# A change to a kernel

A Trainium2 kernel in raw Bass. Each change is traced through the code before it is run; then its result is given, and at the end why.

## The inputs

From the reference program:

~~~python
kernel_name = 'mk_seq_postln_d2_jaxref_r8_9a7290'
~~~

The reference program's inputs, by name, type and shape:

~~~text
L0_attn_hidden_states: float32 [8, 512, 128]
L0_attn_Wq: float32 [128, 1024]
L0_attn_Wk: float32 [128, 1024]
L0_attn_Wv: float32 [128, 1024]
L0_attn_Wo: float32 [1024, 128]
L0_attn_rel_bias_table: float32 [32, 16]
L0_ffn_gate_W: float32 [128, 8]
L0_ffn_gate_b: float32 [8]
L0_ffn_W1: float32 [8, 128, 256]
L0_ffn_b1: float32 [8, 256]
L0_ffn_W2: float32 [8, 256, 128]
L0_ffn_b2: float32 [8, 128]
L0_ffn_ln_gamma: float32 [128]
L0_ffn_ln_beta: float32 [128]
L1_attn_qkv_w: float32 [128, 384]
L1_attn_qkv_b: float32 [384]
L1_attn_qn_scale: float32 [8]
L1_attn_qn_bias: float32 [8]
L1_attn_kn_scale: float32 [8]
L1_attn_kn_bias: float32 [8]
L1_attn_ttt_gate: float32 [128, 512]
L1_attn_ttt_val: float32 [128, 512]
L1_attn_ttt_proj: float32 [512, 128]
L1_attn_proj_w: float32 [128, 128]
L1_attn_proj_b: float32 [128]
L1_ffn_norm_weight: float32 [128]
L1_ffn_router_weight: float32 [16, 128]
L1_ffn_router_bias: float32 [16]
L1_ffn_fc1_weight: float32 [16, 512, 128]
L1_ffn_fc1_bias: float32 [16, 512]
L1_ffn_fc2_weight: float32 [16, 128, 512]
L1_ffn_fc2_bias: float32 [16, 128]
~~~

## The kernel

This version passes the check below. Parts that the changes do not touch are left out, as marked.

~~~python
from contextlib import ExitStack
import math
import numpy as np
import concourse.bass as bass
from concourse import mybir
from concourse.alu_op_type import AluOpType as ALU
F32 = mybir.dt.float32
F32R = mybir.dt.float32r
FP16 = mybir.dt.float16
BF16 = mybir.dt.bfloat16
I32 = mybir.dt.int32
U32 = mybir.dt.uint32
ACT = mybir.ActivationFunctionType
AX = mybir.AxisListType
P = 128
D = 128
BATCH, SEQ = 8, 512
N_TOK = BATCH * SEQ
TILES = N_TOK // P
CHUNKS = N_TOK // 512
HEADS, D_KV = 16, 64
BUCKETS, MAX_DIST = 32, 128
# ... lines 23 to 25 left out
    half, exact = BUCKETS // 2, BUCKETS // 4
# ... lines 27 to 33 left out
class Core:
# ... lines 35 to 38 left out
    def sem(self, name):
        self.n += 1
        self.semaphores.append(self.nc.alloc_semaphore(f"{name}_{self.n}"))
        return self.semaphores[-1]
# ... lines 43 to 46 left out
    def sb(self, stack, name, shape, dt=F32):
        self.n += 1
        return stack.enter_context(self.nc.sbuf_tensor(f"{name}_{self.n}", shape, dt))
    def ps(self, stack, name, shape, dt=F32):
        self.n += 1
        return stack.enter_context(self.nc.psum_tensor(f"{name}_{self.n}", shape, dt))
BIAS_W = SEQ + (SEQ // P - 1) * P
PASSES = ((0, 0), (0, 1), (1, 0))
def attention(core, ins, keep):
    nc = core.nc
    x, ident, wo, bias = (keep[k] for k in ("x", "ident", "wo", "bias"))
# ... lines 58 to 61 left out
    PAIRS = HEADS // 2
# ... lines 63 to 68 left out
    with ExitStack() as st:
# ... lines 70 to 79 left out
        table, line = core.sb(st, "table", [BUCKETS, HEADS]), core.sb(st, "line", [HEADS, 2 * SEQ])
        spare = [flat(prob[1][a][:, :, :]) for a in range(2)]
        whole = [spare[i // 2][:, i % 2 * 2 * SEQ:(i % 2 + 1) * 2 * SEQ] for i in range(3)]
# ... lines 83 to 94 left out
        w_in = [core.sem(f"w_in{i}") for i in range(3)]
# ... lines 96 to 274 left out
        def _(act):
# ... lines 276 to 287 left out
            def copy_values(p):
                if is_pair(p):
# ... lines 290 to 292 left out
                    first = p % 2 * 2
# ... lines 294 to 355 left out
        def _(dve):
# ... lines 357 to 367 left out
            def rest_of_values(p):
                if is_pair(p):
                    dve.wait_ge(val_hi, p + 1)
                    first = p % 2 * 2
# ... lines 372 to 374 left out
            def score(p, i, a):
                if is_pair(p):
# ... lines 377 to 384 left out
                    first = i * P
# ... lines 386 to 444 left out
class Norms:
    GROUPS, G = 4, TILES // 4
    def __init__(self, core, st, scales=1, ends=None):
# ... lines 448 to 450 left out
        self.sums, self.apart, self.spread, self.square, self.var, self.shift = (col(n) for n in ("sums", "apart", "spread", "square", "var", "shift"))
        self.std, self.inv = (core.sb(st, "norm_" + n, [P, scales, TILES]) for n in ("std", "inv"))
        self.eps, self.warm = core.sb(st, "norm_eps", [P, 2]), core.sb(st, "norm_warm", [P, 1])
# ... lines 454 to 456 left out
    def of(self, g):
        return slice(self.ends[g - 1] if g else 0, self.ends[g])
# ... lines 459 to 461 left out
    def moments(self, dve, g, k):
        of, raw = self.of(g), self.raw
# ... lines 464 to 492 left out
def steps(eng, step, total, lag, peel, period=2):
# ... lines 494 to 503 left out
def flat(ap):
    return ap.rearrange("p a b -> p (a b)")
# ... lines 506 to 509 left out
    hot, top, gb, w1, b1_rows, ident = (keep[k] for k in ("hot", "top", "gb", "w1", "b1_rows", "ident"))
# ... lines 511 to 538 left out
            def then(instruction):
                done[0] += 1
                instruction.then_inc(did, 1)
                dve.wait_ge(did, done[0])
# ... lines 543 to 559 left out
def places_0(core, keep):
    nc = core.nc
    hot, top, source, expert, home = (keep[k] for k in ("hot", "top", "source", "expert", "home"))
    R, K = 2, SLOT_TILES
    with ExitStack() as st:
        ones, before = core.sb(st, "ones", [P, P]), core.sb(st, "before", [P, P])
        lane, tile_no = core.sb(st, "lane", [P, P]), core.sb(st, "tile_no", [P, K])
        token_tile, token_line, pair = core.sb(st, "token_tile", [P, TILES]), core.sb(st, "token_line", [P, 1]), core.sb(st, "pair", [P, TILES, 2])
        carry_t, carry_e = core.sb(st, "carry_t", [P, R * E_0, TILES]), core.sb(st, "carry_e", [P, R, E_0])
        total, run, slot = (core.sb(st, n, [P, R * E_0, TILES]) for n in ("total", "run", "slot"))
# ... lines 570 to 581 left out
        ones_ready, const_ready, counted, did, low_ready, sq_ready, in_lane_ready, what_ready, looked_up, paired, pair_out = (core.sem(n) for n in names)
# ... lines 583 to 632 left out
            def then(instruction):
                nonlocal n
                n += 1
                instruction.then_inc(did, 1)
                dve.wait_ge(did, n)
# ... lines 638 to 682 left out
def experts_0(core, keep, i):
    nc = core.nc
    w1, w2, b2, ident = (keep[k] for k in ("w1", "w2", "b2", "ident"))
    source, expert = keep["source"], keep["expert"]
    table, result = (keep["x_rows"], keep["mid_rows"]) if i == 0 else (keep["mid_rows"], keep["last_rows"])
    IN_W, OUT_W = table.shape[1], result.shape[1]
    X_AT, WEIGHT_AT, SUM_AT = (0, D, D) if i == 0 else (D, 2 * D, 0)
    F, ROW_RING, X_RING, W_RING = H_0 // P, 4, 8, 3
    with ExitStack() as st:
        ring = lambda name, shape, k, dt=F32: [core.sb(st, f"{name}{j}", shape, dt) for j in range(k)]
# ... lines 693 to 699 left out
        gathered, sent = [core.sem(f"gathered{j}") for j in range(X_RING)], [core.sem(f"sent{j}") for j in range(ROW_RING)]
# ... lines 701 to 709 left out
        def _(pool):
            if i == 0:
                pool.wait_ge(keep["x_out"], 64)
            for n in range(SLOT_TILES):
# ... lines 714 to 716 left out
                pool.indirect_dma_start(out=xg[r][:, :], out_offset=None, in_=table,
                                        in_offset=bass.IndirectOffsetOnAxis(ap=source[:, i, n:n + 1], axis=0)).then_inc(gathered[r], 16)
# ... lines 719 to 822 left out
TTT_HEADS, HD = 16, 8
# ... lines 824 to 826 left out
    keep["gate"], keep["val"], keep["projT"] = (core.sb(st, n, [P, HID]) for n in ("gate", "valw", "projT"))
# ... lines 828 to 832 left out
def finish_and_project(core, ins, keep, gamma, beta):
    nc = core.nc
    x, ident, qk, v, ones, turned = (keep[k] for k in ("x", "ident", "qk", "v", "ones", "k_parts"))
    ALL_W, ALL_B, V_AT, HEADS_2 = 5 * D, 8 * D, 4 * D, 2 * TTT_HEADS
    with ExitStack() as st:
# ... lines 838 to 843 left out
        scale, shift = core.sb(st, "scale", [P, 2 * D]), keep["shift"]
# ... lines 845 to 850 left out
        G, GROUPS = inner.G, inner.GROUPS
# ... lines 852 to 860 left out
        of = inner.of
# ... lines 862 to 877 left out
        def _(pool):
            def fetch(g):
                for t in range(g * G, (g + 1) * G):
                    pool.indirect_dma_start(out=f[:, t, :], out_offset=None, in_=keep["last_rows"],
                                            in_offset=bass.IndirectOffsetOnAxis(ap=keep["home"][:, t:t + 1], axis=0)).then_inc(fetched[t // 4], 16)
# ... lines 883 to 889 left out
            for i, wide in enumerate((scale, shift, scale, shift)):
                half = wide[:, (i // 2) * D:(i // 2 + 1) * D].rearrange("p (h d) -> p h d", d=HD)
# ... lines 892 to 896 left out
        def _(pe):
# ... lines 898 to 904 left out
            def project(p):
                c, pair = p // 2, (2 * p, 2 * p + 1)
# ... lines 907 to 1038 left out
        def _(dve):
# ... lines 1040 to 1043 left out
            def spread(norms, g):
# ... lines 1045 to 1128 left out
def enter_ffn_0(core, ins, keep, gamma, beta):
    nc = core.nc
    x, xT, ident = keep["x"], keep["xT"], keep["ident"]
    w1, w2, b2, gw, gb, g_in, w_in, x_out = (keep[k] for k in ("w1", "w2", "b2", "gw", "gb", "g_in", "w_in", "x_out"))
    LAST = Norms.GROUPS - 1
    with ExitStack() as st:
        norms = Norms(core, st)
# ... lines 1136 to 1138 left out
        by_act, by_dve, turn_done, even_copied, odd_copied = (core.sem(n) for n in ("by_act", "by_dve", "turn_done", "even_copied", "odd_copied"))
        block = st.enter_context(nc.Block())
        G = norms.G
# ... lines 1142 to 1229 left out
def ffn_0(core, ins, keep):
    nc = core.nc
    keep["x_rows"] = nc.dram_tensor("x_rows", [N_TOK, D + 2], F32, kind="Internal").ap()
    keep["mid_rows"] = nc.dram_tensor("mid_rows", [SLOT_TILES * P, 2 * D + 1], F32, kind="Internal").ap()
    keep["last_rows"] = nc.dram_tensor("last_rows", [SLOT_TILES * P, D], F32, kind="Internal").ap()
# ... lines 1235 to 1242 left out
        keep["w_in"], keep["x_out"] = w_in, x_out = core.sem("w_in"), core.sem("x_out")
# ... lines 1244 to 1256 left out
def ttt_grads(core, keep, grad_ps):
    nc = core.nc
    qk, v, kT, ident = (keep[k] for k in ("qk", "v", "k_parts", "ident"))
    wp = keep["proj"]
    dwg_ps, dwv_ps, dwp_ps = grad_ps
    RING = 4
    with ExitStack() as st:
        sb = lambda name, shape: [core.sb(st, f"{name}{i}", shape) for i in range(2)]
        parts = lambda name, shape: [core.sb(st, f"{name}_{half}", shape, F32R) for half in ("hi", "lo")]
        two_parts = lambda name, shape: [parts(f"{name}{i}", shape) for i in range(2)]
        ks, ks_parts = sb("ks", [P, D]), two_parts("ks", [P, D])
# ... lines 1268 to 1319 left out
        def _(pe):
# ... lines 1321 to 1325 left out
            whole = lambda two: [half[:, :] for half in two]
# ... lines 1327 to 1453 left out
def newton_schulz(core, keep, grad_ps):
    nc = core.nc
    ident, ones = keep["ident"], keep["ones"]
    gate, val, projT, proj = (keep[k] for k in ("gate", "val", "projT", "proj"))
# ... lines 1458 to 1460 left out
    with ExitStack() as st:
        Xs = [[core.sb(st, f"X{m}_{r}", [P, HID]) for m in range(M)] for r in range(3)]
        X = Xs[0]
        XT = [core.sb(st, f"XT{m}", [P, HC, P]) for m in range(M)]
        sq = core.sb(st, "sq", [P, HID])
        part, norm, inv = core.sb(st, "part", [P, M]), core.sb(st, "norm", [P, M]), core.sb(st, "inv", [P, M])
        A, A2, BA, B, B2, T, T2, G = (([core.sb(st, f"{n}{m}", [P, P]) for m in range(M)])
                                      for n in ("A", "A2", "BA", "B", "B2", "T", "T2", "G"))
# ... lines 1469 to 1482 left out
        first = [X[0][:, :], X[1][:, :], flat(XT[2][:, :, :])]
        second = [flat(XT[0][:, :, :]), flat(XT[1][:, :, :]), X[2][:, :]]
        PAIRS = 2
# ... lines 1486 to 1606 left out
E_1, F_1 = 16, 512
FC = F_1 // P
SEG = P // E_1
CAP = N_TOK // E_1
HALVES = CAP // P
RING, W_RING = 4, 4
ROW_W = D + E_1
ACC_W = D
def output_and_route(core, ins, keep):
    nc = core.nc
    x, qT, wpT, xT, rows, by_expert, ident = (keep[k] for k in ("x", "q_parts", "projT", "xT", "rows", "by_expert", "ident"))
    qk, q_shift = keep["qk"], keep["shift_columns"][:, 0:1]
    with ExitStack() as st:
        pw, pb = core.sb(st, "proj_w", [P, D]), core.sb(st, "proj_b", [P, D])
        wpp = core.sb(st, "wpp", [P, HC, D])
        wg, wv = ([core.sb(st, f"o{n}_{half}", [P, HID], F32R) for half in ("hi", "lo")] for n in ("wg", "wv"))
# ... lines 1623 to 1625 left out
        norms = Norms(core, st, 2, [8, 16, 24, 28, 32])
# ... lines 1627 to 1643 left out
        G, LAST = norms.G, CHUNKS - 1
# ... lines 1645 to 1763 left out
        def _(act):
# ... lines 1765 to 1782 left out
            def copy_chunk(c):
                act.wait_ge(turn_done, c + 1)
                act.copy(xT[:, c * SEQ:(c + 1) * SEQ], flat(turn_ps[:, :, :])).then_inc(xT_ready, 1)
# ... lines 1786 to 1789 left out
            for whole, (hi, _) in trained:
                act.copy(hi[:, :], whole[:, :]).then_inc(w_hi, 1)
            for n in range(CHUNKS):
# ... lines 1793 to 1799 left out
                if n == 0:
                    act.wait_ge(fused, 1)
                    act.copy(flat(wpp[:, :, :]), flat(o_ps[:, :, :])).then_inc(fuse_copied, 1)
                    act.wait_ge(rw_turned, 1)
                    act.copy(rwT[:, :], logit_ps[:, 0, :]).then_inc(rw_copied, 1)
# ... lines 1805 to 1831 left out
        def _(dve):
            def gate(n, c):
                i, b = HC * n + c, c % 2
                dve.wait_ge(sg_ready, i + 1)
                if i >= 2:
                    dve.wait_ge(h_ready, i - 1)
# ... lines 1838 to 1841 left out
                dve.tensor_tensor(hT[n % 2][:, c, :], v_ps[b][:, :], s[b][:, :], ALU.mult).then_inc(h_ready, 1)
# ... lines 1843 to 1851 left out
            def spread(g):
                for k in range(5):
                    norms.moments(dve, g, k)
            def settle(g):
                norms.moments(dve, g, 6)
                norms.moments(dve, g, 7)
                dve.tensor_tensor(ratio[:, norms.of(g)], norms.inv[:, 1, norms.of(g)], norms.std[:, 0, norms.of(g)], ALU.mult).then_inc(ratio_ready, 1)
# ... lines 1859 to 1863 left out
            def apply(t):
                dve.tensor_scalar(x[:, t, :], x[:, t, :], norms.inv[:, 0, t:t + 1], norms.shift[:, t:t + 1], ALU.mult, ALU.add).then_inc(by_dve, 1)
            def row(c):
                dve.wait_ge(ratio_ready, group_of(c) + 1)
                for t in range(4 * c, 4 * c + 4):
                    if t < TILES - 2:
                        dve.wait_ge(by_act, t + 1)
                    else:
                        dve.wait_ge(by_dve, t - TILES + 3)
                    dve.scalar_tensor_tensor(rows[:, t, 0:D], x[:, t, :], ratio[:, t:t + 1], nw[:, :], ALU.mult, ALU.mult).then_inc(row_ready, 1)
            rest_of_q(0)
            for k, (whole, (hi, lo)) in enumerate(trained):
                dve.wait_ge(w_hi, k + 1)
                dve.tensor_tensor(lo[:, :], whole[:, :], hi[:, :].bitcast(F32), ALU.subtract).then_inc(w_lo, 1)
# ... lines 1878 to 1906 left out
            def then(instruction):
                done[0] += 1
                instruction.then_inc(did, 1)
                dve.wait_ge(did, done[0])
            over = lambda v: v[:, :].unsqueeze(2).to_broadcast([P, TILES, E_1])
            dve.wait_ge(logits_done, 1)
            then(dve.tensor_reduce(m[:, :], logit_ps[:, :, :], AX.X, ALU.max))
            then(dve.tensor_tensor(w[:, :, :], logit_ps[:, :, :], over(m), ALU.subtract))
            dve.wait_ge(exp_done, 1)
            then(dve.tensor_reduce(m[:, :], w[:, :, :], AX.X, ALU.add))
            then(dve.reciprocal(r[:, :], m[:, :]))
            then(dve.tensor_tensor(rows[:, :, D:ROW_W], w[:, :, :], over(r), ALU.mult))
def ttt_layer(core, ins, keep):
    for _ in range(TTT_STEPS):
        with ExitStack() as ph:
            grad_ps = (core.ps(ph, "dwg_ps", [P, HID]), core.ps(ph, "dwv_ps", [P, HID]), core.ps(ph, "dwp_ps", [P, HC, D]))
            ttt_grads(core, keep, grad_ps)
# ... lines 1924 to 1936 stand in the diff
        diff, same, before = i32("diff", [P, P]), core.sb(st, "same", [P, P]), core.sb(st, "before", [P, P])
        same_r = core.sb(st, "same_r", [P, P], F32R)
        junk = core.sb(st, "junk", [P, SEQ])
# ... lines 1940 to 1942 left out
        sum_ps = core.ps(st, "sum_ps", [P, 4])
        consts, same_ready, counted, summed, did = (core.sem(n) for n in ("consts", "same_ready", "counted", "summed", "did"))
        rows, b1_all, b2_all = (keep[k] for k in ("rows", "b1_all", "b2_all"))
# ... lines 1946 to 1953 stand in the diff
                sp.dma_start(b1_rows[:, :], ins["L1_ffn_fc1_bias"].rearrange("e (c p) -> (e c) p", p=P)).then_inc(b1_in, 16)
                sp.dma_start(keep["rows_dram"].rearrange("(t p) w -> p t w", p=P), rows[:, :, :]).then_inc(rows_out, 16)
                for e in range(W_RING):
                    sp.dma_start(keep["ew1"][e][:, :, :], ins["L1_ffn_fc1_weight"][e, :, :].rearrange("(c p) d -> p c d", p=P)).then_inc(w_in[e], 16)
                    sp.dma_start(keep["ew2"][e][:, :], ins["L1_ffn_fc2_weight"][e, :, :]).then_inc(w_in[e], 16)
                sp.dma_start(b2_all[:, :], ins["L1_ffn_fc2_bias"].rearrange("e d -> (e d)").partition_broadcast(P)).then_inc(b2_in, 16)
            @block.scalar
# ... lines 1961 to 1966 stand in the diff
                pool.memset(zero[:, :], 0.0).then_inc(zeroed, 1)
                pool.wait_ge(zeroed, 1)
                pool.dma_start(keep["acc_dram"].rearrange("(t p) w -> p t w", p=P),
                               zero[:, :].unsqueeze(1).to_broadcast([P, TILES, ACC_W])).then_inc(acc_cleared, 16)
            @block.vector
            def _(dve):
                n = 0
                def then(instruction):
                    nonlocal n
                    n += 1
                    instruction.then_inc(did, 1)
                    dve.wait_ge(did, n)
# ... lines 1979 to 1991 left out
                for bit in range(BITS - 1, -1, -1):
                    count_from(trial[:, :].bitcast(F32))
                    if bit < BITS - 1:
# ... lines 1995 to 1997 left out
                    dve.wait_ge(summed, BITS - bit + 1)
                    then(dve.tensor_scalar(flip[:, :], sum_ps[:, 0:1], float(CAP), float(1 << bit), ALU.is_ge, ALU.mult))
# ... lines 2000 to 2002 left out
            @block.tensor
            def _(pe):
                for r in range(BITS + 1):
# ... lines 2006 to 2023 stand in the diff
        whole = [core.sb(st, f"whole{g}", [P, 16, 8]) for g in range(2)]
        found = [core.sb(st, f"found{g}", [P, 16, 8]) for g in range(2)]
# ... lines 2026 to 2039 stand in the diff
                               pattern=[[1, P]], channel_multiplier=-1).then_inc(before_ready, 1)
            pool.memset(ones[:, :], 1.0).then_inc(ones_ready, 1)
# ... lines 2042 to 2054 stand in the diff
            def then(instruction):
                nonlocal n
                n += 1
                instruction.then_inc(sel_did, 1)
                dve.wait_ge(sel_did, n)
            t = fixed[:, :].bitcast(F32)
            then(dve.tensor_scalar(above[:, :], by_expert[:, :], t, 0.0, ALU.is_gt, ALU.add, accum_out=totals[:, 0:1]))
            then(dve.tensor_scalar(level[:, :], by_expert[:, :], t, 0.0, ALU.is_equal, ALU.add, accum_out=totals[:, 1:2]))
            dve.wait_ge(ones_ready, 1)
            then(dve.tensor_tensor_scan(run[:, :], ones[:, :], level[:, :], 0.0, ALU.mult, ALU.add))
# ... lines 2065 to 2076 stand in the diff
                                   slot_ps[:, :, :].rearrange("p c (s e) -> p c s e", e=E_1), -1.0, None, ALU.add))
# ... lines 2078 to 2103 stand in the diff
            then_mask(dve.scalar_tensor_tensor(p_col[:, :], p_e[:, :], 2.0, p_hi[:, :], ALU.mult, ALU.add))
            then_mask(dve.tensor_tensor(pair[:, :], p_col[:, :], nums[:, :], ALU.is_equal))
# ... lines 2106 to 2162 stand in the diff
        x_ps = [core.ps(st, f"x_ps{i}", [P, CAP]) for i in range(2)]
        y_ps = [core.ps(st, f"y_ps{i}", [P, HALVES, D]) for i in range(2)]
        names = ("w_turned", "w1_ready", "w2_ready", "gate_ready", "x_turned", "x_ready", "h_done", "h_ready",
# ... lines 2166 to 2172 stand in the diff
        BY_ACT = LAST * G + G // 2
        acc = core.sb(st, "acc", [P, TILES, ACC_W])
        idle, cinv = core.sb(st, "idle", [P, TILES]), core.sb(st, "cinv", [P, TILES])
        acc_in = [core.sem(f"acc_in{g}") for g in range(GROUPS)]
# ... lines 2177 to 2196 stand in the diff
                    sp.wait_ge(by_dve, TILES - BY_ACT)
                sp.dma_start(out.rearrange("b (t p) d -> p (b t) d", p=P)[:, norms.of(g), :], x[:, norms.of(g), :]).then_inc(out_sent, 16)
            sp.wait_ge(out_sent, 16 * GROUPS)
        @block.gpsimd
        def _(pool):
            def gather(k):
                n, a = k // HALVES, k % HALVES
                r = n % X_RING
# ... lines 2205 to 2212 stand in the diff
                else:
                    pool.wait_ge(scattered, 32 * m)
                pool.wait_ge(y_ready, m + 1)
                for a in range(HALVES):
# ... lines 2217 to 2225 stand in the diff
                scatter(m)
                more = min(BEHIND[m % len(BEHIND)], HALVES * E_1 - done)
                for k in range(done, done + more):
                    gather(k)
                done += more
            pool.wait_ge(scattered, 32 * E_1)
        @block.tensor
        def _(pe):
# ... lines 2234 to 2246 stand in the diff
            def turn_rows(n):
                pe.wait_ge(gathered[n % X_RING], 16 * HALVES * visit(n, X_RING))
                if n >= 2:
                    pe.wait_ge(x_ready, n - 1)
                for a in range(HALVES):
                    mm = pe.transpose(x_ps[n % 2][:, a * P:(a + 1) * P], xe[n % X_RING][:, a, 0:D], ident[:, :])
# ... lines 2253 to 2259 stand in the diff
                    mm = pe.matmul(h_ps[c // 2][:, c % 2, :], w1T[n % 2][:, c, :], xeT[n % 2][:, :], start=True, stop=True)
                    if c % 2:
# ... lines 2262 to 2290 stand in the diff
                    act.wait_ge(y_done, n - 1)
                for c in range(FC):
                    act.wait_ge(h_done, 2 * n + c // 2 + 1)
# ... lines 2294 to 2305 stand in the diff
                for t in range(g * G, min((g + 1) * G, BY_ACT)):
                    norms.apply(act, x, t).then_inc(by_act, 1)
                if g < LAST:
                    norms.root(act, g + 1)
# ... lines 2310 to 2316 stand in the diff
            def copy_rows(n):
                dve.wait_ge(x_turned, n + 1)
                if n >= 2:
                    dve.wait_ge(h_done, 2 * (n - 1))
                dve.tensor_copy(xeT[n % 2][:, :], x_ps[n % 2][:, :]).then_inc(x_ready, 1)
                dve.wait_ge(gathered[n % X_RING], 16 * HALVES * visit(n, X_RING))
                dve.tensor_copy(gate[n % X_RING][:, :], xe[n % X_RING][:, :, D + n:D + n + 1].rearrange("p a b -> p (a b)")).then_inc(gate_ready, 1)
            def finish(m):
# ... lines 2325 to 2327 left out
                dve.wait_ge(gate_ready, m + 1)
                dve.wait_ge(y_done, m + 1)
                dve.tensor_tensor(y[r][:, :, :], y_ps[m % 2][:, :, :], b2_all[:, m * D:(m + 1) * D].unsqueeze(1).to_broadcast([P, HALVES, D]),
# ... lines 2331 to 2342 stand in the diff
            dve.scalar_tensor_tensor(idle[:, :], gates, 0.0, gates, ALU.is_le, ALU.add).then_inc(whole, 1)
            dve.wait_ge(whole, 1)
# ... lines 2345 to 2351 stand in the diff
                    if g:
                        norms.moments(dve, g - 1, k)
                for k in range(G):
# ... lines 2355 to 2360 left out
            for t in range(BY_ACT, TILES):
                dve.tensor_scalar(x[:, t, :], x[:, t, :], norms.inv[:, 0, t:t + 1], norms.shift[:, t:t + 1], ALU.mult, ALU.add).then_inc(by_dve, 1)
def ffn_1(core, ins, keep, out):
    nc = core.nc
    keep["rows_dram"] = nc.dram_tensor("rows_dram", [N_TOK, ROW_W], F32, kind="Internal").ap()
    keep["acc_dram"] = nc.dram_tensor("acc_dram", [N_TOK, ACC_W], F32, kind="Internal").ap()
    with ExitStack() as st:
        keep["slots"], keep["gate_sum"] = core.sb(st, "slots", [P, E_1 * HALVES], U32), core.sb(st, "gate_sum", [P, TILES])
        keep["b1_all"], keep["b2_all"] = core.sb(st, "b1_all", [P, E_1 * FC]), core.sb(st, "b2_all", [P, E_1 * D])
        keep["ew1"], keep["ew2"] = ([core.sb(st, f"{n}{i}", shape) for i in range(W_RING)] for n, shape in (("ew1", [P, FC, D]), ("ew2", [P, F_1])))
# ... lines 2371 to 2376 stand in the diff
    core = Core(nc)
    with ExitStack() as st:
        keep = {
            "x": core.sb(st, "x", [P, TILES, D]),
            "ident": core.sb(st, "ident", [P, P]),
            "bias_line": nc.dram_tensor("bias_line", [HEADS, 2 * SEQ], F32, kind="Internal").ap(),
        }
        with ExitStack() as attn:
            part = lambda name, shape: [core.sb(attn, f"{name}_{half}", shape, F32R) for half in ("hi", "lo")]
# ... lines 2386 to 2413 left out
~~~

## The check

Each version is built for the chip and then run in the instruction-level simulator with its race detector on. The run must end, and the outputs must be finite and agree with the reference within bounds. A version can fail by a data race, a semaphore race, a deadlock, NaN or inf, wrong values, a read of memory that it has not written, or a refusal by the build. The simulator fills memory that was never written with NaN and refuses most reads of bytes that still belong to an earlier tile.

## Change 1, to the kernel above

~~~diff
--- before.py
+++ after.py
@@ -1924,13 +1924,17 @@
             newton_schulz(core, keep, grad_ps)
         core.end_of_phase()
     output_and_route(core, ins, keep)
+EARLY_WEIGHTS, EARLY_GATHERS, X_RING_1 = 2, 7, 8
+def gather_rows(pool, keep, k):
+    n, a = k // HALVES, k % HALVES
+    r = n % X_RING_1
+    pool.indirect_dma_start(out=keep["xe"][r][:, a, :], out_offset=None, in_=keep["rows_dram"],
+                            in_offset=bass.IndirectOffsetOnAxis(ap=keep["slots"][:, k:k + 1], axis=0)).then_inc(keep["gathered"][r], 16)
 def choose_1(core, ins, keep):
     nc = core.nc
     by_expert, slots, ident = keep["by_expert"], keep["slots"], keep["ident"]
     BITS = 31
-    ROUNDS = 2
-    G = TILES // ROUNDS
-    ACT_SHARE = G * 5 // 8
+    BY_ACT = 14
     MIDDLE = N_TOK // 2
     with ExitStack() as st:
         i32 = lambda name, shape: core.sb(st, name, shape, I32)
@@ -1946,8 +1950,11 @@
         rows_out, acc_cleared, b2_in, w_in, b_ready = (keep[k] for k in ("rows_out", "acc_cleared", "b2_in", "w_in", "b_ready"))
         zero, b1_rows = core.sb(st, "zero", [P, ACC_W]), core.sb(st, "b1_rows", [E_1 * FC, P])
         zeroed, b1_in, b_turned = (core.sem(n) for n in ("zeroed", "b1_in", "b_turned"))
+        early_turned, early_copied, warmed = (core.sem(n) for n in ("early_turned", "early_copied", "warmed"))
+        warm = core.sb(st, "gelu_warm", [P, 1])
         with ExitStack() as ph:
             b_ps = core.ps(ph, "b_ps", [P, E_1 * FC])
+            early_ps = [core.ps(ph, f"early_ps{i}", [P, FC, P]) for i in range(2)]
             block = ph.enter_context(nc.Block())
             @block.sync
             def _(sp):
@@ -1961,6 +1968,12 @@
             def _(act):
                 act.wait_ge(b_turned, 1)
                 act.copy(b1_all[:, :], b_ps[:, :]).then_inc(b_ready, 1)
+                act.wait_ge(b_ready, 1)
+                act.activation(warm[:, :], b1_all[:, 0:1], ACT.Gelu).then_inc(warmed, 1)
+                for n in range(EARLY_WEIGHTS):
+                    for i, turned_to in enumerate((keep["w1T"][n], keep["w2T"][n])):
+                        act.wait_ge(early_turned, 2 * n + i + 1)
+                        act.copy(flat(turned_to[:, :, :]), flat(early_ps[i][:, :, :])).then_inc(early_copied, 1)
             @block.gpsimd
             def _(pool):
                 pool.iota(diff[:, :], pattern=[[-1, P]], base=P, channel_multiplier=1).then_inc(consts, 1)
@@ -2006,18 +2019,28 @@
                     if r == BITS // 2:
                         pe.wait_ge(b1_in, 16)
                         pe.transpose(b_ps[:, :], b1_rows[:, :], ident[0:E_1 * FC, 0:E_1 * FC]).then_inc(b_turned, 1)
+                    n, i = (r - BITS // 2 - 1) // 2, (r - BITS // 2 - 1) % 2
+                    if 0 <= n < EARLY_WEIGHTS:
+                        if i == 0:
+                            pe.wait_ge(w_in[n], 32)
+                        if n:
+                            pe.wait_ge(early_copied, 2 * (n - 1) + i + 1)
+                        for c in range(FC):
+                            piece = keep["ew1"][n][:, c, :] if i == 0 else keep["ew2"][n][:, c * P:(c + 1) * P]
+                            mm = pe.transpose(early_ps[i][:, c, :], piece, ident[:, :])
+                        mm.then_inc(early_turned, 1)
                     pe.wait_ge(counted, r + 1)
                     pe.matmul(sum_ps[:, 0:2], same_r[:, :], count[:, :], start=True, stop=True).then_inc(summed, 1)
         above, level, run = (core.sb(st, n, [P, SEQ]) for n in ("above", "level", "run"))
         ones = core.sb(st, "ones_row", [P, SEQ])
-        totals, room, offset = core.sb(st, "totals", [P, 2]), core.sb(st, "room", [P, 2]), core.sb(st, "offset", [P, 1])
+        totals, room, offset = core.sb(st, "totals", [P, 2]), core.sb(st, "room", [P, 3]), core.sb(st, "offset", [P, 1])
         sel_total = core.sb(st, "sel_total", [P, 1])
         slot_i, hi_i, lo_i = i32("slot_i", [P, TILES, E_1]), i32("hi_i", [P, TILES, E_1]), i32("lo_i", [P, TILES, E_1])
         hi, lo = core.sb(st, "hi", [P, TILES, E_1], FP16), core.sb(st, "lo", [P, TILES, E_1], FP16)
         slot_ps = core.ps(st, "slot_ps", [P, 4, P])
         before_ready, sel_did, offs_done, turned = (core.sem(n) for n in ("before_ready", "sel_did", "offs_done", "turned"))
-        ones_ready = core.sem("ones_ready")
-        H, L = ([core.sb(st, f"{n}{i}", [P, G, 2, 16, 8], FP16) for i in range(ROUNDS)] for n in "HL")
+        ones_ready, offset_ready = core.sem("ones_ready"), core.sem("offset_ready")
+        H, L = ([core.sb(st, f"{n}{i}", [P, TILES, 16, 8], FP16) for i in range(2)] for n in "HL")
         number, taken = core.sb(st, "number", [P, TILES]), core.sb(st, "taken", [P, TILES, E_1])
         nums, diag, mod8, pair = core.sb(st, "nums", [P, 16]), core.sb(st, "diag", [P, 8]), core.sb(st, "mod8", [P, 8]), core.sb(st, "pair", [P, 16])
         p_i, p_e, p_hi, p_col = (i32(n, [P, 16]) for n in ("p_i", "p_e", "p_hi", "p_col"))
@@ -2026,14 +2049,15 @@
         index = [core.sb(st, f"index{g}", [P, 16]) for g in range(2)]
         spread = [core.sb(st, f"spread{g}", [P, 8, 16]) for g in range(2)]
         token_ps = [core.ps(st, f"token_ps{g}", [P, 16, 8]) for g in range(2)]
-        index_ps = core.ps(st, "index_ps", [P, E_1 * HALVES])
+        index_ps = [core.ps(st, f"index_ps{g}", [P, 16]) for g in range(2)]
+        spread_ready = core.sem("spread_ready")
         tables, masks, lo_ready, h_ready, l_ready, by_act, by_dve, part_done, slots_done = (core.sem(n) for n in (
             "tables", "masks", "lo_ready", "h_ready", "l_ready", "by_act", "by_dve", "part_done", "slots_done"))
         block = st.enter_context(nc.Block())
-        one_hot = lambda table, n, digit, r: (table[r][:, :, :, n, :], digit[:, r * G:(r + 1) * G, :].rearrange("p t (g e) -> p t g e", g=2), float(n))
-        tiles_of_act = lambda r: range(r * G, r * G + ACT_SHARE)
-        tiles_of_dve = lambda r: range(r * G + ACT_SHARE, (r + 1) * G)
-        lows = lambda t: L[t // G][:, t % G, :, :, :].rearrange("p g n e -> p (g n e)")
+        slots_ready = core.sem("slots_ready")
+        one_hot = lambda table, n, digit, g: (table[g][:, :, n, :], digit[:, :, 8 * g:8 * (g + 1)], float(n))
+        of_act, of_dve = range(BY_ACT), range(BY_ACT, TILES)
+        lows = lambda g, t: flat(L[g][:, t, :, :])
         @block.gpsimd
         def _(pool):
             pool.affine_select(out=before[:, :], in_=same[:, :], compare_op=ALU.is_gt, fill=0.0, base=0,
@@ -2042,13 +2066,17 @@
             pool.iota(nums[:, :], pattern=[[1, 16]], base=0, channel_multiplier=0, allow_small_or_imprecise_dtypes=True).then_inc(tables, 1)
             pool.iota(number[:, :], pattern=[[P, TILES]], base=-MIDDLE, channel_multiplier=1, allow_small_or_imprecise_dtypes=True).then_inc(tables, 1)
             pool.iota(p_i[:, :], pattern=[[0, 16]], base=0, channel_multiplier=1).then_inc(tables, 1)
+            pool.wait_ge(rows_out, 16)
+            pool.wait_ge(slots_ready, 1)
+            for k in range(EARLY_GATHERS):
+                gather_rows(pool, keep, k)
         @block.scalar
         def _(act):
             act.wait_ge(tables, 2)
-            for r in range(ROUNDS):
-                act.wait_ge(l_ready, 16 * (r + 1))
-                for t in tiles_of_act(r):
-                    act.activation(lows(t), lows(t), ACT.Copy, scale=number[:, t:t + 1]).then_inc(by_act, 1)
+            for g in range(2):
+                act.wait_ge(l_ready, 16 * (g + 1))
+                for t in of_act:
+                    act.activation(lows(g, t), lows(g, t), ACT.Copy, scale=number[:, t:t + 1]).then_inc(by_act, 1)
         @block.vector
         def _(dve):
             n = 0
@@ -2065,12 +2093,14 @@
             dve.wait_ge(offs_done, 1)
             then(dve.tensor_scalar(room[:, 0:1], sum_ps[:, 1:2], -1.0, float(CAP), ALU.mult, ALU.add))
             then(dve.tensor_tensor(room[:, 1:2], room[:, 0:1], sum_ps[:, 2:3], ALU.subtract))
+            then(dve.scalar_tensor_tensor(room[:, 2:3], room[:, 1:2], 0.0, totals[:, 1:2], ALU.max, ALU.min))
+            then(dve.tensor_tensor(sel_total[:, :], room[:, 2:3], totals[:, 0:1], ALU.add))
             then(dve.scalar_tensor_tensor(level[:, :], run[:, :], room[:, 1:2], level[:, :], ALU.is_le, ALU.mult))
             then(dve.tensor_tensor(above[:, :], above[:, :], level[:, :], ALU.add))
+            dve.wait_ge(offs_done, 2)
+            dve.tensor_copy(offset[:, :], sum_ps[:, 3:4]).then_inc(offset_ready, 1)
             then(dve.tensor_tensor_scan(run[:, :], ones[:, :], above[:, :], 0.0, ALU.mult, ALU.add))
-            then(dve.tensor_copy(sel_total[:, :], run[:, SEQ - 1:SEQ]))
-            dve.wait_ge(offs_done, 2)
-            then(dve.tensor_copy(offset[:, :], sum_ps[:, 3:4]))
+            dve.wait_ge(offset_ready, 1)
             then(dve.scalar_tensor_tensor(run[:, :], run[:, :], offset[:, :], above[:, :], ALU.add, ALU.mult))
             dve.wait_ge(turned, 1)
             then(dve.tensor_scalar(slot_i[:, :, :].rearrange("p (s c) e -> p c s e", c=4),
@@ -2078,26 +2108,40 @@
             then(dve.tensor_single_scalar(flat(lo_i[:, :, :]), flat(slot_i[:, :, :]), 15, ALU.bitwise_and))
             then(dve.tensor_copy(flat(lo[:, :, :]), flat(lo_i[:, :, :])))
             dve.tensor_single_scalar(flat(hi_i[:, :, :]), flat(slot_i[:, :, :]), 4, ALU.arith_shift_right).then_inc(lo_ready, 1)
-            for r in range(ROUNDS):
+            n_masks = 0
+            def then_mask(instruction):
+                nonlocal n_masks
+                n_masks += 1
+                instruction.then_inc(masks, 1)
+                dve.wait_ge(masks, n_masks)
+            def low_tables(g, ks):
+                for k in ks:
+                    out, digit, value = one_hot(L, k, lo, g)
+                    dve.tensor_scalar(out, digit, value, None, ALU.is_equal).then_inc(l_ready, 1)
+            def high_tables(g):
                 for k in range(16):
-                    out, digit, value = one_hot(L, k, lo, r)
-                    dve.tensor_scalar(out, digit, value, None, ALU.is_equal).then_inc(l_ready, 1)
-                if r == 0:
-                    dve.wait_ge(lo_ready, 1)
-                    then(dve.tensor_copy(flat(hi[:, :, :]), flat(hi_i[:, :, :])))
-                for k in range(16):
-                    out, digit, value = one_hot(H, k, hi, r)
+                    out, digit, value = one_hot(H, k, hi, g)
                     dve.tensor_scalar(out, digit, value, None, ALU.is_equal).then_inc(h_ready, 1)
-                dve.wait_ge(tables, 3)
-                dve.wait_ge(l_ready, 16 * (r + 1))
-                for t in tiles_of_dve(r):
-                    dve.tensor_scalar(lows(t), lows(t), number[:, t:t + 1], None, ALU.mult).then_inc(by_dve, 1)
-            n = 0
-            def then_mask(instruction):
-                nonlocal n
-                n += 1
-                instruction.then_inc(masks, 1)
-                dve.wait_ge(masks, n)
+            def number_lows(g):
+                dve.wait_ge(l_ready, 16 * (g + 1))
+                for t in of_dve:
+                    dve.tensor_scalar(lows(g, t), lows(g, t), number[:, t:t + 1], None, ALU.mult).then_inc(by_dve, 1)
+            def tokens(g):
+                dve.wait_ge(part_done, g + 1)
+                then_mask(dve.tensor_scalar(whole[g][:, :, :], token_ps[g][:, :, :], float(MIDDLE), None, ALU.add))
+                then_mask(dve.tensor_tensor(found[g][:, :, :], whole[g][:, :, :], diag[:, :].unsqueeze(1).to_broadcast([P, 16, 8]), ALU.mult))
+                then_mask(dve.tensor_reduce(index[g][:, :], found[g][:, :, :], AX.X, ALU.add))
+                dve.tensor_tensor(spread[g][:, :, :], index[g][:, :].unsqueeze(1).to_broadcast([P, 8, 16]),
+                                  mod8[:, :].unsqueeze(2).to_broadcast([P, 8, 16]), ALU.mult).then_inc(spread_ready, 1)
+            def copy_slots(g):
+                dve.wait_ge(slots_done, g + 1)
+                dve.tensor_copy(slots[:, 16 * g:16 * (g + 1)], index_ps[g][:, :]).then_inc(slots_ready, 1)
+            low_tables(0, range(16))
+            dve.wait_ge(lo_ready, 1)
+            then(dve.tensor_copy(flat(hi[:, :, :]), flat(hi_i[:, :, :])))
+            high_tables(0)
+            dve.wait_ge(tables, 3)
+            number_lows(0)
             then_mask(dve.tensor_single_scalar(p_e[:, :], p_i[:, :], 7, ALU.bitwise_and))
             then_mask(dve.tensor_tensor(diag[:, :], p_e[:, 0:8], nums[:, 0:8], ALU.is_equal))
             then_mask(dve.tensor_single_scalar(p_hi[:, :], p_i[:, :], 6, ALU.arith_shift_right))
@@ -2106,57 +2150,58 @@
             then_mask(dve.tensor_single_scalar(p_hi[:, :], p_i[:, :], 3, ALU.arith_shift_right))
             then_mask(dve.tensor_single_scalar(p_hi[:, :], p_hi[:, :], 7, ALU.bitwise_and))
             then_mask(dve.tensor_tensor(mod8[:, :], p_hi[:, 0:8], nums[:, 0:8], ALU.is_equal))
+            tokens(0)
+            low_tables(1, range(6))
+            copy_slots(0)
+            low_tables(1, range(6, 16))
+            high_tables(1)
+            number_lows(1)
             then_mask(dve.scalar_tensor_tensor(taken[:, :, :], hi[:, :, :], 0.0, keep["rows"][:, :, D:ROW_W], ALU.is_ge, ALU.mult))
-            then_mask(dve.tensor_reduce(keep["gate_sum"][:, :], taken[:, :, :], AX.X, ALU.add))
-            dve.wait_ge(part_done, 1)
-            for g in range(2):
-                then_mask(dve.tensor_scalar(whole[g][:, :, :], token_ps[g][:, :, :], float(MIDDLE), None, ALU.add))
-                then_mask(dve.tensor_tensor(found[g][:, :, :], whole[g][:, :, :], diag[:, :].unsqueeze(1).to_broadcast([P, 16, 8]), ALU.mult))
-                then_mask(dve.tensor_reduce(index[g][:, :], found[g][:, :, :], AX.X, ALU.add))
-                then_mask(dve.tensor_tensor(spread[g][:, :, :], index[g][:, :].unsqueeze(1).to_broadcast([P, 8, 16]),
-                                            mod8[:, :].unsqueeze(2).to_broadcast([P, 8, 16]), ALU.mult))
-            dve.wait_ge(slots_done, 1)
-            then_mask(dve.tensor_copy(slots[:, :], index_ps[:, :]))
+            dve.tensor_reduce(keep["gate_sum"][:, :], taken[:, :, :], AX.X, ALU.add)
+            tokens(1)
+            copy_slots(1)
+            dve.wait_ge(slots_ready, 2)
         @block.tensor
         def _(pe):
             pe.wait_ge(before_ready, 1)
             pe.wait_ge(sel_did, 2)
             pe.matmul(sum_ps[:, 1:2], same[:, :], totals[:, 0:1], start=True, stop=True)
             pe.matmul(sum_ps[:, 2:3], before[:, :], totals[:, 1:2], start=True, stop=True).then_inc(offs_done, 1)
-            pe.wait_ge(sel_did, 9)
+            pe.wait_ge(sel_did, 7)
             pe.matmul(sum_ps[:, 3:4], before[:, :], sel_total[:, :], start=True, stop=True).then_inc(offs_done, 1)
             pe.wait_ge(sel_did, 11)
             for c in range(4):
                 mm = pe.transpose(slot_ps[:, c, :], run[:, c * P:(c + 1) * P], ident[:, :])
             mm.then_inc(turned, 1)
-            def join(t):
-                for g in range(2):
-                    mm = pe.matmul(flat(token_ps[g][:, :, :]), flat(H[t // G][:, t % G, g, :, :]), flat(L[t // G][:, t % G, g, :, :]), start=(t == 0), stop=(t == TILES - 1))
-                return mm
-            for r in range(ROUNDS):
-                pe.wait_ge(h_ready, 16 * (r + 1))
-                for i, t in enumerate(tiles_of_act(r)):
-                    pe.wait_ge(by_act, ACT_SHARE * r + i + 1)
-                    join(t)
-                for i, t in enumerate(tiles_of_dve(r)):
-                    pe.wait_ge(by_dve, (G - ACT_SHARE) * r + i + 1)
-                    mm = join(t)
-            mm.then_inc(part_done, 1)
+            def join(g, t, first, last):
+                return pe.matmul(flat(token_ps[g][:, :, :]), flat(H[g][:, t, :, :]), flat(L[g][:, t, :, :]), start=first, stop=last)
             for g in range(2):
-                pe.wait_ge(masks, 10 + 4 * (g + 1))
-                mm = pe.matmul(index_ps[:, g * 16:(g + 1) * 16], spread[g][:, :, :].rearrange("p m l -> p (m l)"), pair[:, :], start=True, stop=True)
-            mm.then_inc(slots_done, 1)
+                pe.wait_ge(h_ready, 16 * (g + 1))
+                for i, t in enumerate(of_act):
+                    if i >= BY_ACT // 2:
+                        break
+                    pe.wait_ge(by_act, BY_ACT * g + i + 1)
+                    join(g, t, i == 0, False)
+                for i, t in enumerate(of_dve):
+                    pe.wait_ge(by_dve, len(of_dve) * g + i + 1)
+                    join(g, t, False, False)
+                for i in range(BY_ACT // 2, BY_ACT):
+                    pe.wait_ge(by_act, BY_ACT * g + i + 1)
+                    mm = join(g, of_act[i], False, i == BY_ACT - 1)
+                mm.then_inc(part_done, 1)
+                pe.wait_ge(spread_ready, g + 1)
+                pe.matmul(index_ps[g][:, :], spread[g][:, :, :].rearrange("p m l -> p (m l)"), pair[:, :], start=True, stop=True).then_inc(slots_done, 1)
 def experts_1(core, ins, keep, out):
     nc = core.nc
     x = keep["x"]
     slots, ident, b1_all, b2_all = (keep[k] for k in ("slots", "ident", "b1_all", "b2_all"))
     rows_dram, acc_dram = keep["rows_dram"], keep["acc_dram"]
     w1, w2, w_in = keep["ew1"], keep["ew2"], keep["w_in"]
-    X_RING = 8
+    X_RING, PRE = X_RING_1, EARLY_WEIGHTS
+    w1T, w2T, xe, gathered = (keep[k] for k in ("w1T", "w2T", "xe", "gathered"))
     with ExitStack() as st:
         ring = lambda name, shape, k: [core.sb(st, f"{name}{i}", shape) for i in range(k)]
-        w1T, w2T = ring("w1T", [P, FC, P], 2), ring("w2T", [P, FC, D], 3)
-        xe, gate = ring("xe", [P, HALVES, ROW_W], X_RING), ring("gate", [P, HALVES], X_RING)
+        gate = ring("gate", [P, HALVES], X_RING)
         xeT, hT, y = ring("xeT", [P, CAP], 2), ring("ehT", [P, FC, CAP], 2), ring("ey", [P, HALVES, ACC_W], RING)
         w_ps = [core.ps(st, f"w_ps{i}", [P, FC, P]) for i in range(2)]
         h_ps = [core.ps(st, f"eh_ps{i}", [P, 2, CAP]) for i in range(2)]
@@ -2166,7 +2211,6 @@
                  "y_done", "y_biased", "y_ready", "scattered")
         (w_turned, w1_ready, w2_ready, gate_ready, x_turned, x_ready, h_done, h_ready,
          y_done, y_biased, y_ready, scattered) = (core.sem(n) for n in names)
-        gathered = [core.sem(f"gathered{i}") for i in range(X_RING)]
         norms = Norms(core, st)
         G, GROUPS = norms.G, norms.GROUPS
         LAST = GROUPS - 1
@@ -2177,20 +2221,22 @@
         whole, cinv_ready, added, by_act, by_dve, out_sent = (core.sem(n) for n in ("whole", "cinv_ready", "added", "by_act", "by_dve", "out_sent"))
         block = st.enter_context(nc.Block())
         visit = lambda n, k: n // k + 1
-        FIRST = 10
-        BEHIND = (2, 2, 1)
-        def load_sums(eng, g):
-            eng.dma_start(acc[:, norms.of(g), :], acc_dram.rearrange("(t p) w -> p t w", p=P)[:, norms.of(g), :]).then_inc(acc_in[g], 16)
+        FIRST = 12
+        BEHIND = (2, 1, 1)
+        def load_sums(eng, half):
+            for g in range(GROUPS):
+                tiles = slice(G * g + G // 2 * half, G * g + G // 2 * (half + 1))
+                eng.dma_start(acc[:, tiles, :], acc_dram.rearrange("(t p) w -> p t w", p=P)[:, tiles, :]).then_inc(acc_in[g], 16)
         @block.sync
         def _(sp):
             for n in range(W_RING, E_1):
                 r = n % W_RING
-                sp.wait_ge(w_turned, 2 * (n - W_RING) + 2)
+                if n - W_RING >= PRE:
+                    sp.wait_ge(w_turned, 2 * (n - W_RING - PRE) + 2)
                 sp.dma_start(w1[r][:, :, :], ins["L1_ffn_fc1_weight"][n, :, :].rearrange("(c p) d -> p c d", p=P)).then_inc(w_in[r], 16)
                 sp.dma_start(w2[r][:, :], ins["L1_ffn_fc2_weight"][n, :, :]).then_inc(w_in[r], 16)
             sp.wait_ge(scattered, 32 * E_1)
-            for g in range(0, GROUPS, 2):
-                load_sums(sp, g)
+            load_sums(sp, 0)
             for g in range(GROUPS):
                 sp.wait_ge(by_act, min(G * (g + 1), BY_ACT))
                 if g == LAST:
@@ -2205,8 +2251,7 @@
                 if n >= X_RING and a == 0:
                     pool.wait_ge(x_turned, n - X_RING + 1)
                     pool.wait_ge(gate_ready, n - X_RING + 1)
-                pool.indirect_dma_start(out=xe[r][:, a, :], out_offset=None, in_=rows_dram,
-                                        in_offset=bass.IndirectOffsetOnAxis(ap=slots[:, k:k + 1], axis=0)).then_inc(gathered[r], 16)
+                gather_rows(pool, keep, k)
             def scatter(m):
                 if m == 0:
                     pool.wait_ge(keep["acc_cleared"], 16)
@@ -2217,9 +2262,8 @@
                     k = HALVES * m + a
                     pool.indirect_dma_start(out=acc_dram, out_offset=bass.IndirectOffsetOnAxis(ap=slots[:, k:k + 1], axis=0),
                                             in_=y[m % RING][:, a, :], in_offset=None, compute_op=ALU.add).then_inc(scattered, 16)
-            pool.wait_ge(keep["rows_out"], 16)
             norms.constants(pool)
-            for k in range(FIRST):
+            for k in range(EARLY_GATHERS, FIRST):
                 gather(k)
             done = FIRST
             for m in range(E_1):
@@ -2234,13 +2278,13 @@
             def turn_weights(n):
                 r = n % W_RING
                 pe.wait_ge(w_in[r], 32 * visit(n, W_RING))
-                if n >= 1:
-                    pe.wait_ge(w1_ready, n)
+                if n > PRE:
+                    pe.wait_ge(w1_ready, n - PRE)
                 for c in range(FC):
                     mm = pe.transpose(w_ps[0][:, c, :], w1[r][:, c, :], ident[:, :])
                 mm.then_inc(w_turned, 1)
-                if n >= 1:
-                    pe.wait_ge(w2_ready, n)
+                if n > PRE:
+                    pe.wait_ge(w2_ready, n - PRE)
                 for c in range(FC):
                     mm = pe.transpose(w_ps[1][:, c, :], w2[r][:, c * P:(c + 1) * P], ident[:, :])
                 mm.then_inc(w_turned, 1)
@@ -2253,7 +2297,8 @@
                 mm.then_inc(x_turned, 1)
             def first_layer(n):
                 pe.wait_ge(x_ready, n + 1)
-                pe.wait_ge(w1_ready, n + 1)
+                if n >= PRE:
+                    pe.wait_ge(w1_ready, n + 1 - PRE)
                 for c in range(FC):
                     if c % 2 == 0 and n >= 1:
                         pe.wait_ge(h_ready, 2 * n - 1 + c // 2)
@@ -2262,29 +2307,29 @@
                         mm.then_inc(h_done, 1)
             def second_layer(m):
                 pe.wait_ge(h_ready, 2 * (m + 1))
-                pe.wait_ge(w2_ready, m + 1)
+                if m >= PRE:
+                    pe.wait_ge(w2_ready, m + 1 - PRE)
                 if m >= 2:
                     pe.wait_ge(y_biased, m - 1)
                 for a in range(HALVES):
                     for c in range(FC):
                         mm = pe.matmul(y_ps[m % 2][:, a, :], hT[m % 2][:, c, a * P:(a + 1) * P], w2T[m % 3][:, c, :], start=(c == 0), stop=(c == FC - 1))
                 mm.then_inc(y_done, 1)
-            turn_weights(0)
             turn_rows(0)
             for n in range(E_1):
                 first_layer(n)
+                if PRE <= n + 1 < E_1:
+                    turn_weights(n + 1)
                 if n + 1 < E_1:
-                    turn_weights(n + 1)
                     turn_rows(n + 1)
                 second_layer(n)
         @block.scalar
         def _(act):
             def copy_w1(n):
-                act.wait_ge(w_turned, 2 * n + 1)
+                act.wait_ge(w_turned, 2 * (n - PRE) + 1)
                 if n >= 2:
                     act.wait_ge(h_done, 2 * (n - 1))
                 act.copy(flat(w1T[n % 2][:, :, :]), flat(w_ps[0][:, :, :])).then_inc(w1_ready, 1)
-            copy_w1(0)
             act.wait_ge(keep["b_ready"], 1)
             for n in range(E_1):
                 if n >= 2:
@@ -2294,12 +2339,11 @@
                     g = act.activation(hT[n % 2][:, c, :], h_ps[c // 2][:, c % 2, :], ACT.Gelu, bias=b1_all[:, FC * n + c:FC * n + c + 1])
                     if c % 2:
                         g.then_inc(h_ready, 1)
-                if n + 1 < E_1:
+                if PRE <= n + 1 < E_1:
                     copy_w1(n + 1)
             norms.warm_up(act)
             act.wait_ge(scattered, 32 * E_1)
-            for g in range(1, GROUPS, 2):
-                load_sums(act, g)
+            load_sums(act, 1)
             norms.root(act, 0)
             for g in range(GROUPS):
                 act.wait_ge(norms.shift_ready, g + 1)
@@ -2310,7 +2354,7 @@
         @block.vector
         def _(dve):
             def copy_w2(n):
-                dve.wait_ge(w_turned, 2 * n + 2)
+                dve.wait_ge(w_turned, 2 * (n - PRE) + 2)
                 if n >= 3:
                     dve.wait_ge(y_done, n - 2)
                 dve.tensor_copy(flat(w2T[n % 3][:, :, :]), flat(w_ps[1][:, :, :])).then_inc(w2_ready, 1)
@@ -2331,12 +2375,12 @@
                                   ALU.add).then_inc(y_biased, 1)
                 dve.wait_ge(y_biased, m + 1)
                 dve.tensor_tensor(y[r][:, :, :], y[r][:, :, :], gate[m % X_RING][:, :].unsqueeze(2).to_broadcast([P, HALVES, D]), ALU.mult).then_inc(y_ready, 1)
-            copy_w2(0)
             dve.wait_ge(keep["b2_in"], 16)
             copy_rows(0)
             for n in range(E_1):
+                if PRE <= n + 1 < E_1:
+                    copy_w2(n + 1)
                 if n + 1 < E_1:
-                    copy_w2(n + 1)
                     copy_rows(n + 1)
                 finish(n)
             gates = keep["gate_sum"][:, :]
@@ -2345,7 +2389,7 @@
             dve.reciprocal(cinv[:, :], idle[:, :]).then_inc(cinv_ready, 1)
             dve.wait_ge(cinv_ready, 1)
             for g in range(GROUPS):
-                dve.wait_ge(acc_in[g], 16)
+                dve.wait_ge(acc_in[g], 32)
                 for k in range(G):
                     t = g * G + k
                     dve.scalar_tensor_tensor(x[:, t, :], acc[:, t, :], cinv[:, t:t + 1], x[:, t, :], ALU.mult, ALU.add).then_inc(added, 1)
@@ -2371,6 +2415,9 @@
         for name in ("rows_out", "acc_cleared", "b2_in", "b_ready"):
             keep[name] = core.sem(name)
         keep["w_in"] = [core.sem(f"w_in{i}") for i in range(W_RING)]
+        keep["w1T"], keep["w2T"] = ([core.sb(st, f"{n}{i}", [P, FC, P]) for i in range(k)] for n, k in (("w1T", 2), ("w2T", 3)))
+        keep["xe"] = [core.sb(st, f"xe{i}", [P, HALVES, ROW_W]) for i in range(X_RING_1)]
+        keep["gathered"] = [core.sem(f"gathered{i}") for i in range(X_RING_1)]
         choose_1(core, ins, keep)
         experts_1(core, ins, keep, out)
 def build(nc, ins, out, stop="all"):
~~~

### Trace

1. The hunks in order.
   - H1: new `EARLY_WEIGHTS, EARLY_GATHERS, X_RING_1 = 2, 7, 8`, helper `gather_rows`, and `BY_ACT = 14`.
   - H2: semaphores `early_turned`, `early_copied`, `warmed`; tile `warm`; PSUM `early_ps` (two of [P,4,128] fp32).
   - H3: ScalarE adds a Gelu warm-up and copies into `w1T`, `w2T`.
   - H4: TensorE adds early transposes inside the counting loop. `room` grows to three columns, H and L are indexed by expert half, and `index_ps` is split in two.
   - H5: Pool starts seven gathers, and ScalarE's numbering loop changes.
   - H6: `sel_total` comes from `room[:, 2:3]`, and the `offset` copy moves.
   - H7: DVE tables, tokens and slots run per half.
   - H8: TensorE's `join` runs per half, with `sel_did` waits 7 and 11.
   - H9: in `experts_1`, `w1T`, `w2T`, `xe`, `gathered` come from `keep`; `FIRST = 12`, `BEHIND = (2, 1, 1)`; sums load in halves.
   - H10: SP, TensorE, ScalarE and DVE counts shift by `PRE`.
   - H11: `acc_in` waits 32, and the new allocations sit in `ffn_1`.

2. Early weights, loop r = 0..31 with `BITS // 2` = 15. At r=15 the index is -1, so n = -1 and the branch is skipped. For r=16..19, (n,i) = (0,0),(0,1),(1,0),(1,1); r=20 gives n=2, skipped. At n=1 the waits `early_copied` >= 1 and >= 2 match the copies of n=0. ScalarE waits `early_turned` 1, 2, 3, 4 against four increments. `w_in[n]` >= 32 covers both weight DMAs, which SP issues without needing TensorE. Each `early_ps` is 4*128*4 = 2048 bytes, one bank; with `sum_ps` and `b_ps` that is four banks, and the second block needs 1+1+2+2 = six. Nobody waits for the last two copies directly, but ScalarE is strict FIFO, and TensorE later waits on ScalarE's `by_act`. Closed.

3. Do the `sel_did` counts still name the right instruction? Numbered: above 1, level 2, scan 3, room0 4, room1 5, room2 6, sel_total 7, level 8, above 9, scan 10, run 11. The wait for 7 releases the matmul on `sel_total`, after both reads of `sum_ps` are done, so no bank overlap. The `offset` copy follows `offs_done` 2, and the last op waits `offset_ready` 1. The value min(max(room,0), ties) + above equals the sum of the selected mask. The counts agree.

4. Tables by half. `one_hot` pairs `table[g][:, :, n, :]` and `digit[:, :, 8g:8g+8]`, both [P,32,8]. `l_ready` reaches 16 before half 0 is scaled and 32 before half 1; L[0] and L[1] are separate tiles. TensorE joins tiles 0..6 (by_act 1..7), 14..31 (by_dve 1..18), 7..13 (by_act 8..14); for half 1 the offsets are 14 and 18. `start` falls on the first join, `stop` on the last. Is DVE reading `token_ps[0]` while TensorE writes its bank? TensorE then sits at `pe.wait_ge(spread_ready, g + 1)`, which follows those reads. `copy_slots(0)` comes before `high_tables(1)` on DVE, so TensorE's half 1, gated by `h_ready` 32, starts later. No collision.

5. Early gathers, k = 0..6: Pool waits `rows_out` 16 and `slots_ready` 1, which covers columns 0..15 of `slots`. DVE's later write hits columns 16..31. Destinations are `xe[0..3]`, with `gathered[3]` left at 16 until k=7 arrives. These names live in `ffn_1`'s stack, so they survive `choose_1`. `gate_sum`'s reduce has no increment, but later DVE instructions that are waited for follow it in FIFO order, and its reader is DVE.

6. Counts in `experts_1`. `turn_weights(2)` raises `w_turned` to 2; `copy_w1(2)` waits 1 and `copy_w2(2)` waits 2. `first_layer(2)` waits `w1_ready` 1, `second_layer(2)` waits `w2_ready` 1. SP's n=4,5 reload ring slots 0,1, whose contents were turned in the earlier block; n=6 waits `w_turned` 2, the turn of weight 2. The last, n=15, waits 2*(11-2)+2 = 20, given by weight 11. Consistent. `acc_in[g]` gets two 16s and is awaited at 32.

7. The gather schedule has new constants: does the pool issue each row block before something it waits for needs it? Pool does `scatter(m)`, then `more = min(BEHIND[m % len(BEHIND)], HALVES * E_1 - done)` gathers. `scatter(m)` holds `pool.wait_ge(y_ready, m + 1)`. TensorE runs `first_layer(n)`, `turn_weights(n + 1)`, `turn_rows(n + 1)`, `second_layer(n)`, so y of expert m needs rows of expert m+1. Those are gathers k < 2m+4, to be issued before `scatter(m)` for m < 15.

8. Running it: `done` before `scatter(m)` starts at 12 and grows by 2,1,1 repeating.
   - m=0: 12 (need 4); m=1: 14 (6); m=2: 15 (8); m=3: 16 (10).
   - m=6: 20 (16); m=9: 24 (22); m=10: 26 (24); m=11: 27 (26).
   - m=12: 28 (28); m=13: 30 (30).
   - m=14: 12 + 4*4 + 2 + 1 = 31 (need 32).

   At m=14 gather k=31 has not been issued. The old constants give 10 + 4*5 + 2 + 2 = 34, capped at 32, so the earlier kernel was clear.

9. Following m=14. k=31 is expert 15, half 1, ring r = 15 % 8 = 7. `gathered[7]` has 16 each from k=14, 15, 30, which is 48. TensorE at n=14 reaches `turn_rows(15)`: `pe.wait_ge(gathered[n % X_RING], 16 * HALVES * visit(n, X_RING))` = 32 * 2 = 64. It stops there, before `second_layer(14)`, so `y_done` stays at 14. DVE at n=14 stops in `copy_rows(15)` on `x_turned` 16, ahead of `finish(14)`, so `y_ready` stays at 14. Pool waits for `y_ready` 15 in `scatter(14)`, and k=31 follows that scatter in Pool's program. No other line issues k=31: the early block covers 0..6 and the `FIRST` loop 7..11. The cycle Pool -> DVE/TensorE -> Pool is closed and holds on every schedule.

10. Weighing: steps 2 to 6 leave no fault in the early transposes, selection, half tables or shifted weight counts. Steps 8 and 9 give a circular wait at the fifteenth scatter, certain whatever the timing. The forecast is that the run stops with Pool, TensorE and DVE waiting on each other.

Verdict before the run: it deadlocks (chance of passing: 3 in 100).

### Result

The version deadlocked.

~~~text
DeadlockException: Deadlock detected!
simulate(): machine quiescent with 11 timeline(s) still parked — deadlock:
  Core 0: DVE waits for PE, PE waits for PL, PL waits for DVE.
  Core 0: DVE is stuck at I-32756 (EventSemaphore, just before kernel.py:2365): x_turned_982 (Sem148) is 15 and must be >= 16. PE I-32293 (Matmult, kernel.py:2296) would add 1, but comes 2 instructions after I-32291, where PE is stuck.
  Core 0: PE is stuck at I-32291 (EventSemaphore, just before kernel.py:2296): gathered7_867 (Sem115) is 48 and must be >= 64. PL I-31802 (DMACopy, kernel.py:1931) would add 16, but comes 5 instructions after I-31795, where PL is stuck.
  Core 0: PL is stuck at I-31795 (RegisterMove, just before kernel.py:2263): y_ready_988 (Sem154) is 14 and must be >= 15. DVE I-32765 (TensorTensor, kernel.py:2377) would add 1, but comes 5 instructions after I-32756, where DVE is stuck; 1 more instruction would add to it.
  Core 0: SP is stuck at I-31574 (DMACopy, kernel.py:2
~~~

## Trying a fix

Steps 8 and 9 found this fault. `gathered7_867` at 48 of 64 is the missing k=31; `x_turned_982` at 15 of 16 and `y_ready_988` at 14 of 15 are the stops in `copy_rows(15)` and `scatter(14)`. One more gather up front supplies k=31 and keeps `BEHIND`.

~~~diff
--- before.py
+++ after.py
@@ -2222,5 +2222,5 @@
         block = st.enter_context(nc.Block())
         visit = lambda n, k: n // k + 1
-        FIRST = 12
+        FIRST = 13
         BEHIND = (2, 1, 1)
         def load_sums(eng, half):
~~~

With thirteen gathers first, `done` before `scatter(12)`, `scatter(13)` and `scatter(14)` is 29, 31 and 32, against needs of 28, 30 and 32; earlier scatters also have enough. The added k=12 belongs to expert 6, so it meets no ring wait and overwrites no slot in use. No space or semaphore total changes. What remains is a fault in the tail that the deadlock hid: the halved `load_sums`, the `acc_in` wait for 32, or the values. Chance of passing: 92 in 100.

The patched version passed the check.

The run confirms that k=31 is now issued in time and that the tail finishes with values in bounds; the patched version was not run on a chip. The patch cures the fault and keeps the change, with one more gather before the first scatter. It leaves one spare gather at `scatter(12)`, 29 against a need of 28, and one at `scatter(13)`, 31 against 30; at `scatter(14)` all 32 are needed and all 32 have been issued. By the same count, adding one to any entry of `BEHIND` would also mend it.

## Why change 1 failed

The deciding rule comes from the code: gathers and scatters share one Pool program, so a gather that `scatter(m)` depends on must be issued before it. Before the change, `FIRST` and `BEHIND` kept the total at or above that need at each scatter.

A chip would hang as well, by the code's own waits (not run); the Trainium skill's hang-debugging page names an unsatisfiable set of semaphore waits as a usual cause.

The trace in hindsight. The forecast was right: steps 8 and 9 decided it, and they hold. The pass of the patched version, which differs only in `FIRST`, settles in the simulator the doubts closed in steps 2 to 6: early weights, `sel_did` counts, half tables, early gathers and shifted weight counts. Step 2 took SP's early weight DMAs as free of TensorE; SP's program in that block is printed whole and holds no wait.

To carry over. When a change retunes how many gathers one queue issues between waits that depend on those gathers, add up the running total before every wait through the last trips and compare it with what the consumers ahead of that wait need.
